# Layer 1 router logits computed on the Vector engine from token rows, with the context buffer reused for the router weights

A Trainium2 kernel in raw Bass, reviewed for correctness before it was run.

## The reference

~~~python
import numpy as np
import jax
import jax.numpy as jnp
def _softmax(x, axis=-1):
    return jax.nn.softmax(x, axis=axis)
def _gelu(x):
    return jax.nn.gelu(x, approximate=True)
def _silu(x):
    return jax.nn.silu(x)
def _sigmoid(x):
    return jax.nn.sigmoid(x)
def _layernorm(x, axis=-1, eps=1e-05):
    m = jnp.mean(x, axis=axis, keepdims=True)
    v = jnp.var(x, axis=axis, keepdims=True)
    return (x - m) / jnp.sqrt(v + eps)
def _scatter_add(tgt, idx, src, axis=0):
    return tgt.at[idx].add(src)
def _segment_sum(src, seg, n):
    return jax.ops.segment_sum(src, seg, n)
kernel_name = 'mk_flamingo_gated_d2_seqx_r4_555cb6'
def setup_inputs(seed: int=0):
    np.random.seed(seed)
    _w = jnp.asarray
    def _rec_inputs():
        import jax
        import jax.numpy as jnp
        _rk = jax.random.key(seed)
        x = 7.22e-05 + 1 * jax.random.normal(jax.random.fold_in(_rk, 1), (1, 2048, 256), jnp.float32)
        _lenS = 2048 - jax.random.randint(jax.random.fold_in(_rk, 7), (1,), 0, max(1, 2048 // 4) + 1, jnp.int32)
        _lenS2 = 1601 - jax.random.randint(jax.random.fold_in(_rk, 8), (1,), 0, max(1, 1601 // 4) + 1, jnp.int32)
        _ctx_768P = jax.random.normal(jax.random.fold_in(_rk, 11), (1, 16, 192), jnp.float32)
        _ctx_768c = jax.random.dirichlet(jax.random.fold_in(_rk, 511), 0.3 * jnp.ones((16,), jnp.float32), (1, 1601))
        _ctx_768t = jnp.einsum('bsk,bkd->bsd', _ctx_768c, _ctx_768P)
        _ctx_768t = _ctx_768t * jax.lax.rsqrt(jnp.mean(jnp.square(_ctx_768t)) + 1e-12) * 0.953939
        ctx_768 = -0.000191848 + 0.999787 * (_ctx_768t + 0.3 * jax.random.normal(jax.random.fold_in(_rk, 611), (1, 1601, 192), jnp.float32))
        _g = jax.random.normal(jax.random.fold_in(_rk, 9001), (2, 2), jnp.float32)
        _g = jnp.sign(_g) * jnp.maximum(jnp.abs(_g), 1.0) + (_g == 0) * 1.0
        g_xattn = _g[0]
        g_ffn = _g[1]
        return (x, ctx_768, g_xattn, g_ffn)
    x, ctx_768, g_xattn, g_ffn = _rec_inputs()
    def _L0_xattn_setup():
        import jax, jax.numpy as jnp
        import numpy as np
        N_HEADS = 16
        key = jax.random.key(seed)
        ks = jax.random.split(key, 8)
        b, l, m = (8, 256, 256)
        d_embed, d_cross = (256, 192)
        s_q = 1.0 / np.sqrt(d_embed)
        s_kv = 1.0 / np.sqrt(d_cross)
        return {'x': jax.random.normal(ks[0], (b, l, d_embed), jnp.float32), 'y': jax.random.normal(ks[1], (b, m, d_cross), jnp.float32), 'Wq': jax.random.normal(ks[2], (d_embed, d_embed), jnp.float32) * s_q, 'bq': jax.random.normal(ks[3], (d_embed,), jnp.float32) * 0.01, 'Wkv': jax.random.normal(ks[4], (2 * d_embed, d_cross), jnp.float32) * s_kv, 'bkv': jax.random.normal(ks[5], (2 * d_embed,), jnp.float32) * 0.01, 'Wo': jax.random.normal(ks[6], (d_embed, d_embed), jnp.float32) * s_q, 'bo': jax.random.normal(ks[7], (d_embed,), jnp.float32) * 0.01}
    _L0_xattn_all = _L0_xattn_setup()
    _L0_xattn_in = {k: v for k, v in _L0_xattn_all.items() if k in ('Wq', 'bq', 'Wkv', 'bkv', 'Wo', 'bo')}
    del _L0_xattn_all
    def _L0_ffn_setup():
        import jax, jax.numpy as jnp
        import numpy as np
        B, S, H, F, E = (1, 512, 256, 512, 8)
        def _swiglu(x, wg, wu, wd):
            return jax.nn.silu(x @ wg.T) * (x @ wu.T) @ wd.T
        key = jax.random.key(seed)
        ks = jax.random.split(key, 8)
        sc = 1.0 / np.sqrt(H)
        scf = 1.0 / np.sqrt(F)
        return {'hidden_states': jax.random.normal(ks[0], (B, S, H), jnp.float32), 'gate_w': jax.random.normal(ks[1], (E, H), jnp.float32) * sc, 'shared_gate': jax.random.normal(ks[2], (F, H), jnp.float32) * sc, 'shared_up': jax.random.normal(ks[3], (F, H), jnp.float32) * sc, 'shared_down': jax.random.normal(ks[4], (H, F), jnp.float32) * scf, 'r_gate': jax.random.normal(ks[5], (E, F, H), jnp.float32) * sc, 'r_up': jax.random.normal(ks[6], (E, F, H), jnp.float32) * sc, 'r_down': jax.random.normal(ks[7], (E, H, F), jnp.float32) * scf}
    _L0_ffn_all = _L0_ffn_setup()
    _L0_ffn_in = {k: v for k, v in _L0_ffn_all.items() if k in ('gate_w', 'shared_gate', 'shared_up', 'shared_down', 'r_gate', 'r_up', 'r_down')}
    del _L0_ffn_all
    def _L1_xattn_setup():
        import jax, jax.numpy as jnp
        import numpy as np
        IMAGE_DIM = 256
        TEXT_DIM = 192
        NUM_HEADS = 16
        HEAD_DIM = IMAGE_DIM // NUM_HEADS
        key = jax.random.key(seed)
        ks = jax.random.split(key, 14)
        B, N, M = (4, 1024, 128)
        s_img = 1.0 / np.sqrt(IMAGE_DIM)
        s_txt = 1.0 / np.sqrt(TEXT_DIM)
        s_ff = 1.0 / np.sqrt(2 * IMAGE_DIM)
        return {'x': jax.random.normal(ks[0], (B, N, IMAGE_DIM), jnp.float32), 'y': jax.random.normal(ks[1], (B, M, TEXT_DIM), jnp.float32), 'Wq': jax.random.normal(ks[2], (IMAGE_DIM, IMAGE_DIM), jnp.float32) * s_img, 'bq': jax.random.normal(ks[3], (IMAGE_DIM,), jnp.float32) * s_img, 'Wk': jax.random.normal(ks[4], (TEXT_DIM, IMAGE_DIM), jnp.float32) * s_txt, 'bk': jax.random.normal(ks[5], (IMAGE_DIM,), jnp.float32) * s_txt, 'Wv': jax.random.normal(ks[6], (TEXT_DIM, IMAGE_DIM), jnp.float32) * s_txt, 'bv': jax.random.normal(ks[7], (IMAGE_DIM,), jnp.float32) * s_txt, 'W1': jax.random.normal(ks[8], (IMAGE_DIM, 2 * IMAGE_DIM), jnp.float32) * s_img, 'b1': jax.random.normal(ks[9], (2 * IMAGE_DIM,), jnp.float32) * s_img, 'W2': jax.random.normal(ks[10], (2 * IMAGE_DIM, IMAGE_DIM), jnp.float32) * s_ff, 'b2': jax.random.normal(ks[11], (IMAGE_DIM,), jnp.float32) * s_ff}
    _L1_xattn_all = _L1_xattn_setup()
    _L1_xattn_in = {k: v for k, v in _L1_xattn_all.items() if k in ('Wq', 'bq', 'Wk', 'bk', 'Wv', 'bv', 'W1', 'b1', 'W2', 'b2')}
    del _L1_xattn_all
    def _L1_ffn_setup():
        import jax, jax.numpy as jnp
        import numpy as np
        D_MODEL = 256
        N_EXPERTS = 8
        TOP_K = 2
        LN_EPS = 1e-05
        key = jax.random.key(seed)
        ks = jax.random.split(key, 8)
        B, S, d, E = (2, 512, D_MODEL, N_EXPERTS)
        f = 2 * d
        s_in = 0.02
        return {'x': jax.random.normal(ks[0], (B, S, d), jnp.float32), 'Wg': jax.random.normal(ks[1], (d, E), jnp.float32) * s_in, 'bg': jnp.zeros((E,), jnp.float32), 'W1': jax.random.normal(ks[2], (E, d, f), jnp.float32) * s_in, 'b1': jnp.zeros((E, f), jnp.float32), 'W2': jax.random.normal(ks[3], (E, f, d), jnp.float32) * s_in, 'b2': jnp.zeros((E, d), jnp.float32), 'gamma': jnp.ones((d,), jnp.float32), 'beta': jnp.zeros((d,), jnp.float32)}
    _L1_ffn_all = _L1_ffn_setup()
    _L1_ffn_in = {k: v for k, v in _L1_ffn_all.items() if k in ('Wg', 'bg', 'W1', 'b1', 'W2', 'b2', 'gamma', 'beta')}
    del _L1_ffn_all
    return {'x': x, 'ctx_768': ctx_768, 'g_xattn': g_xattn, 'g_ffn': g_ffn, 'L0_xattn_Wq': _L0_xattn_in['Wq'], 'L0_xattn_bq': _L0_xattn_in['bq'], 'L0_xattn_Wkv': _L0_xattn_in['Wkv'], 'L0_xattn_bkv': _L0_xattn_in['bkv'], 'L0_xattn_Wo': _L0_xattn_in['Wo'], 'L0_xattn_bo': _L0_xattn_in['bo'], 'L0_ffn_gate_w': _L0_ffn_in['gate_w'], 'L0_ffn_shared_gate': _L0_ffn_in['shared_gate'], 'L0_ffn_shared_up': _L0_ffn_in['shared_up'], 'L0_ffn_shared_down': _L0_ffn_in['shared_down'], 'L0_ffn_r_gate': _L0_ffn_in['r_gate'], 'L0_ffn_r_up': _L0_ffn_in['r_up'], 'L0_ffn_r_down': _L0_ffn_in['r_down'], 'L1_xattn_Wq': _L1_xattn_in['Wq'], 'L1_xattn_bq': _L1_xattn_in['bq'], 'L1_xattn_Wk': _L1_xattn_in['Wk'], 'L1_xattn_bk': _L1_xattn_in['bk'], 'L1_xattn_Wv': _L1_xattn_in['Wv'], 'L1_xattn_bv': _L1_xattn_in['bv'], 'L1_xattn_W1': _L1_xattn_in['W1'], 'L1_xattn_b1': _L1_xattn_in['b1'], 'L1_xattn_W2': _L1_xattn_in['W2'], 'L1_xattn_b2': _L1_xattn_in['b2'], 'L1_ffn_Wg': _L1_ffn_in['Wg'], 'L1_ffn_bg': _L1_ffn_in['bg'], 'L1_ffn_W1': _L1_ffn_in['W1'], 'L1_ffn_b1': _L1_ffn_in['b1'], 'L1_ffn_W2': _L1_ffn_in['W2'], 'L1_ffn_b2': _L1_ffn_in['b2'], 'L1_ffn_gamma': _L1_ffn_in['gamma'], 'L1_ffn_beta': _L1_ffn_in['beta']}
def reference(x, ctx_768, g_xattn, g_ffn, L0_xattn_Wq, L0_xattn_bq, L0_xattn_Wkv, L0_xattn_bkv, L0_xattn_Wo, L0_xattn_bo, L0_ffn_gate_w, L0_ffn_shared_gate, L0_ffn_shared_up, L0_ffn_shared_down, L0_ffn_r_gate, L0_ffn_r_up, L0_ffn_r_down, L1_xattn_Wq, L1_xattn_bq, L1_xattn_Wk, L1_xattn_bk, L1_xattn_Wv, L1_xattn_bv, L1_xattn_W1, L1_xattn_b1, L1_xattn_W2, L1_xattn_b2, L1_ffn_Wg, L1_ffn_bg, L1_ffn_W1, L1_ffn_b1, L1_ffn_W2, L1_ffn_b2, L1_ffn_gamma, L1_ffn_beta):
    import jax
    import jax.numpy as jnp
    def _L0_xattn_ref(x, y, Wq, bq, Wkv, bkv, Wo, bo):
        import jax, jax.numpy as jnp
        import numpy as np
        N_HEADS = 16
        b, l, d = x.shape
        m = y.shape[1]
        h = N_HEADS
        dh = d // h
        q = (jnp.einsum('bld,ed->ble', x, Wq) + bq).reshape(b, l, h, dh)
        kv = (jnp.einsum('bmc,ec->bme', y, Wkv) + bkv).reshape(b, m, h, 2 * dh)
        k, v = (kv[..., :dh], kv[..., dh:])
        scale = 1.0 / jnp.sqrt(jnp.asarray(dh, x.dtype))
        att = jax.nn.softmax(jnp.einsum('blhd,bmhd->blmh', q, k) * scale, axis=2)
        out = jnp.einsum('blmh,bmhd->blhd', att, v).reshape(b, l, d)
        return jnp.einsum('bld,ed->ble', out, Wo) + bo
    def _L0_ffn_ref(hidden_states, gate_w, shared_gate, shared_up, shared_down, r_gate, r_up, r_down):
        import jax, jax.numpy as jnp
        import numpy as np
        B, S, H, F, E = (1, 512, 256, 512, 8)
        def _swiglu(x, wg, wu, wd):
            return jax.nn.silu(x @ wg.T) * (x @ wu.T) @ wd.T
        b, s, h = hidden_states.shape
        x = hidden_states.reshape(-1, h)
        shared_out = _swiglu(x, shared_gate, shared_up, shared_down)
        logits = x @ gate_w.T
        top_id = jnp.argmax(logits, axis=-1)
        score = jax.nn.sigmoid(jnp.max(logits, axis=-1))
        xs = x * score[:, None]
        def body(acc, ws):
            wg, wu, wd, e = ws
            xe = jnp.where((top_id == e)[:, None], xs, 0.0)
            return (acc + _swiglu(xe, wg, wu, wd), None)
        acc0 = jnp.zeros_like(x)
        routed_out, _ = jax.lax.scan(body, acc0, (r_gate, r_up, r_down, jnp.arange(E)))
        return (shared_out + routed_out).reshape(b, s, h)
    def _L1_xattn_ref(x, y, Wq, bq, Wk, bk, Wv, bv, W1, b1, W2, b2):
        import jax, jax.numpy as jnp
        import numpy as np
        IMAGE_DIM = 256
        TEXT_DIM = 192
        NUM_HEADS = 16
        HEAD_DIM = IMAGE_DIM // NUM_HEADS
        B, N, _ = x.shape
        M = y.shape[1]
        q = (x @ Wq + bq).reshape(B, N, NUM_HEADS, HEAD_DIM)
        k = (y @ Wk + bk).reshape(B, M, NUM_HEADS, HEAD_DIM)
        v = (y @ Wv + bv).reshape(B, M, NUM_HEADS, HEAD_DIM)
        scale = 1.0 / np.sqrt(HEAD_DIM)
        scores = jnp.einsum('bnhd,bmhd->bhnm', q, k) * scale
        attn = jax.nn.softmax(scores, axis=-1)
        out = jnp.einsum('bhnm,bmhd->bnhd', attn, v).reshape(B, N, IMAGE_DIM)
        h = jax.nn.relu(out @ W1 + b1)
        return h @ W2 + b2
    def _L1_ffn_ref(x, Wg, bg, W1, b1, W2, b2, gamma, beta):
        import jax, jax.numpy as jnp
        import numpy as np
        D_MODEL = 256
        N_EXPERTS = 8
        TOP_K = 2
        LN_EPS = 1e-05
        logits = jnp.einsum('bsd,de->bse', x, Wg) + bg
        topk_vals, topk_idx = jax.lax.top_k(logits, TOP_K)
        topk_w = jax.nn.softmax(topk_vals, axis=-1)
        h = jax.nn.relu(jnp.einsum('bsd,edf->bsef', x, W1) + b1)
        eo = jnp.einsum('bsef,efd->bsed', h, W2) + b2
        sel = jnp.take_along_axis(eo, topk_idx[..., None], axis=2)
        mixed = jnp.sum(sel * topk_w[..., None], axis=2)
        y = mixed + x
        mu = jnp.mean(y, axis=-1, keepdims=True)
        var = jnp.mean(jnp.square(y - mu), axis=-1, keepdims=True)
        return gamma * (y - mu) * jax.lax.rsqrt(var + LN_EPS) + beta
    x = x + jnp.tanh(g_xattn[0]) * _L0_xattn_ref(_layernorm(x, axis=-1), ctx_768, L0_xattn_Wq, L0_xattn_bq, L0_xattn_Wkv, L0_xattn_bkv, L0_xattn_Wo, L0_xattn_bo)
    x = x + jnp.tanh(g_ffn[0]) * _L0_ffn_ref(_layernorm(x, axis=-1), L0_ffn_gate_w, L0_ffn_shared_gate, L0_ffn_shared_up, L0_ffn_shared_down, L0_ffn_r_gate, L0_ffn_r_up, L0_ffn_r_down)
    x = x + jnp.tanh(g_xattn[1]) * _L1_xattn_ref(_layernorm(x, axis=-1), ctx_768, L1_xattn_Wq, L1_xattn_bq, L1_xattn_Wk, L1_xattn_bk, L1_xattn_Wv, L1_xattn_bv, L1_xattn_W1, L1_xattn_b1, L1_xattn_W2, L1_xattn_b2)
    x = x + jnp.tanh(g_ffn[1]) * _L1_ffn_ref(_layernorm(x, axis=-1), L1_ffn_Wg, L1_ffn_bg, L1_ffn_W1, L1_ffn_b1, L1_ffn_W2, L1_ffn_b2, L1_ffn_gamma, L1_ffn_beta)
    return x
_drawn_inputs = setup_inputs
def setup_inputs(seed=0):
    import zlib
    import numpy as np
    out = dict(_drawn_inputs(seed))
    spreads = {'g_ffn': (-1.0, 0.2),
     'L1_ffn_bg': (0.0, 0.1),
     'L1_ffn_b1': (0.0, 0.1),
     'L1_ffn_b2': (0.0, 0.1),
     'L1_ffn_gamma': (1.0, 0.2),
     'L1_ffn_beta': (0.0, 0.1)}
    factors = {'L0_xattn_bq': 5.741, 'L0_xattn_bo': 2.877, 'L1_xattn_bq': 4.734, 'L1_xattn_bk': 8.0}
    for name, (base, spread) in spreads.items():
        noise = np.random.default_rng([zlib.crc32(name.encode()), seed]).standard_normal(out[name].shape)
        drawn = base * np.exp(spread * noise) if base else spread * noise
        out[name] = jnp.asarray(drawn.astype(out[name].dtype))
    for name, factor in factors.items():
        out[name] = (out[name] * factor).astype(out[name].dtype)
    return out
~~~

## The kernel before

This version passed the check below.

Parts that the change does not touch are left out, as marked.

~~~python
from contextlib import ExitStack
import concourse.bass as bass
from concourse import mybir
F32 = mybir.dt.float32
BF16 = mybir.dt.bfloat16
I32 = mybir.dt.int32
U32 = mybir.dt.uint32
ALU = mybir.AluOpType
ACT = mybir.ActivationFunctionType
AX = mybir.AxisListType
P = 128
S, D = 2048, 256
M, C = 1601, 192
H, DH = 16, 16
F, E = 512, 8
EPS = 1e-5
SCALE = 1.0 / DH ** 0.5
NT = S // P
KD = D // P
NC = -(-M // P)
MP = NC * P
CH = C // 2
QB = 512
NB = S // QB
TB = QB // P
HG = 4
NG = H // HG
KB = MP // 4
KLAST = M - 3 * KB
VW = 32
ROWS = 6 * DH
SHIFT = 3
STEPS = NG * NC * 2
SB = 3
PARTS = 3
RING = 6
ROWBUFS = 4
PIECES = 4
LAG = 2
KC = KB // 4
MW = (M - 1) // 4 + 1
SAFE = 40.0
KSLOT = [0, 1, 2, 0, 1, 0]
QSLOT = [0, 1, 2, 1, 2, 2]
RUNS = [(0, 0, 0, 3), (3, 0, 1, 2), (5, 0, 2, 1)]
NL = 2 * (S // P) // 4
# ... lines 47 to 55 left out
def build(nc, a, out):
    ctx = ExitStack()
    with ctx:
        def sb(name, shape, dt=F32):
            return ctx.enter_context(nc.sbuf_tensor(name, shape, dt))
        layers = [Layer(0), Layer(1)]
        k_img = [nc.dram_tensor(f"k_img{l}", [3, DH, H, MP], BF16).ap() for l in range(2)]
        q_img = [nc.dram_tensor(f"q_img{l}", [3, DH, H, S], BF16).ap() for l in range(2)]
        shift_dram = [nc.dram_tensor(f"shift{l}", [SHIFT, H, S], BF16).ap() for l in range(2)]
        xn_img = [nc.dram_tensor(f"xn_img{l.n}", [S, D], F32).ap() for l in layers]
        y_tok = [nc.dram_tensor(f"y_tok{l.n}", [3 * S + P, D], F32).ap() for l in layers]
        x = sb("x", [P, NT, D])
        xn = sb("xn", [P, NT, D])
        zero = sb("zero", [P, D])
        scales = sb("scales", [P, 2, NT])
        code, pad = sb("code", [P, 48]), sb("pad", [P, 48])
        dest, fetch = sb("dest", [P, 48], U32), sb("fetch", [P, 48], U32)
        iota_row, iota_turn = sb("iota_row", [P, P]), sb("iota_turn", [P, 2 * NT])
        own_row, pad_row = sb("own_row", [P, 2]), sb("pad_row", [P, 1])
        ctxT = sb("ctxT", [CH + 1, 2, MP])
        ident = sb("ident", [P, P])
        below = sb("below", [P, P])
        ones = sb("ones", [P, P])
        head_sum = sb("head_sum", [P, H])
        head_rows = sb("head_rows", [P, H], BF16)
        norms = [sb(f"norms{l}", [P, 8]) for l in range(2)]
        top2 = sb("top2", [P, 2])
        eb1 = sb("eb1", [P, E, 4])
        tops = sb("tops", [1, 4])
        unsafe = sb("unsafe", [P, 1], I32)
        iota8 = sb("iota8", [P, E])
        iota_tile = sb("iota_tile", [P, 48])
# ... lines 88 to 90 left out
        wq = wqkv[:, 0, :].rearrange("p (k d) -> p k d", d=D)
        wk = wqkv[0:CH + 1, 1, :].rearrange("p (k d) -> p k d", d=D)
        wv = wqkv[0:CH + 1, 2, :].rearrange("p (k d) -> p k d", d=D)
        bq = sb("bq", [P, KD])
        w1 = sb("w1", [P, KD, 2 * D])
# ... lines 96 to 126 left out
        PROBS = at
# ... lines 128 to 156 left out
        G = KD * F
# ... lines 158 to 164 left out
        DOWN_KEPT = (PROBS - at) // (4 * D)
# ... lines 166 to 174 left out
        for L in layers:
            at = 2 * 2 * NT * E
            in_tile[L.n], at = view(work, at, [L.slots, L.tiles + 1], BF16)
            token_in_tile[L.n], at = view(work, at, [L.slots, 2 * (L.tiles + 1)], BF16)
            in_row[L.n], at = view(work, at, [L.slots, P], BF16)
        diag = view(arena, 14 * G, [2, NT, P])[0]
        got = [view(arena, i * PROBS, [NT, D])[0] for i in range(2)]
        flat = lambda t: t.rearrange("p a b -> p (a b)")
        halves = lambda t: [t[:, k, :] for k in range(KD)]
        rxT = [[halves(t) for t in (hidT[:, 0:KD, :], hidT[:, KD:2 * KD, :], w1[:, :, :],
                                    flat(w2[:, :, :]).rearrange("p (k q) -> p k q", q=QB))],
               [[view(arena, PROBS + 4 * 2 * QB, [QB])[0], y_tmp]] * NB]
        at = 0
        rows_in = [None] * ROWBUFS
        rowsT = [None] * 2
        act_g = [None] * 2
        hT = [None] * 2
        rows_out = [None] * 2
        w_now = [[None] * 2, [None] * 2]
        for i in range(ROWBUFS):
            rows_in[i], at = view(work, at, [D])
        for i in range(2):
            rowsT[i], at = view(work, at, [KD, P])
            act_g[i], at = view(work, at, [4, P])
            hT[i], at = view(work, at, [4, P])
# ... lines 200 to 213 left out
        TS = 2 * NT
        lg = sb("lg", [P, NT, E])
        mx = sb("mx", [P, NT, 8])
        ix = sb("ix", [P, NT, 8], U32)
# ... lines 218 to 225 left out
        slotf = sb("slotf", [P, TS])
        slot, rank = sb("slot", [P, TS], I32), sb("rank", [P, TS], I32)
        rankf, startf = sb("rankf", [P, TS]), sb("startf", [P, TS])
        tilef = sb("tilef", [P, 48])
        tile_e = sb("tile_e", [P, 48], I32)
        gamma, beta = wqkv[:, 3, 0:D], wqkv[:, 3, D:2 * D]
        ps = ctx.enter_context(nc.psum_tensor("ps", [P, 8, 512], F32))
        sems = {}
        def sem(name):
            if name not in sems:
                sems[name] = nc.alloc_semaphore(name)
            return sems[name]
        def free_semaphores():
            nc.clear_and_free_semaphores(list(sems.values()))
            nc.all_engine_barrier()
            sems.clear()
        class Chain:
            def __init__(self, eng, name):
                self.eng, self.sem, self.n = eng, sem(name), 0
            def __call__(self, ins):
                self.n += 1
                ins.then_inc(self.sem, 1)
                self.eng.wait_ge(self.sem, self.n)
        def spread(ap, n):
            return ap.rearrange("(a n) -> a n", a=1).broadcast_to([P, n])
        kept = {}
        def keep(name):
            if name not in kept:
                kept[name] = nc.alloc_semaphore(name)
            return kept[name]
        s_x = [keep(f"x_in{b}") for b in range(NB)]
        s_zero, s_set, s_pads = keep("zero_set"), keep("consts_set"), keep("context_padded")
# ... lines 258 to 260 left out
        def load_wk(eng, l):
            for k in range(2):
                eng.dma_start(wk[0:CH, k, :], a[f"wk{l}"][k * CH:(k + 1) * CH, :]).then_inc(s_wk[l], 16)
            eng.dma_start(wk[CH:CH + 1, 1, :], a[f"bk{l}"].rearrange("(a n) -> a n", a=1)).then_inc(s_wk[l], 16)
        def load_wv(eng, l):
            for k in range(2):
                eng.dma_start(wv[0:CH, k, :], a[f"wv{l}"][k * CH:(k + 1) * CH, :]).then_inc(s_wv[l], 16)
            eng.dma_start(wv[CH:CH + 1, 1, :], a[f"bv{l}"].rearrange("(a n) -> a n", a=1)).then_inc(s_wv[l], 16)
        def project_k(l, ko, n, bank):
            for ki in range(2):
# ... lines 271 to 284 left out
        def load_k2(eng, l, g, done):
            rows = k_img[l].rearrange("j d h s -> (j d) h s")
            for i, kj, _, n in RUNS:
                eng.dma_start(k2[i * DH:(i + n) * DH, HG * g:HG * g + HG, :],
                              rows[kj * DH:(kj + n) * DH, HG * g:HG * g + HG, :]).then_inc(done, 16)
        def load_wq(eng, l):
            for k in range(KD):
# ... lines 292 to 311 left out
        def spread_ones(eng, done, n=1):
            eng.wait_ge(s_kones, 2 * n)
            eng.dma_start(k2[ROWS:ROWS + SHIFT, 1:H, :],
                          k2[ROWS:ROWS + SHIFT, 0:1, :].broadcast_to([SHIFT, H - 1, MP])).then_inc(done, 16)
        def consts_dve():
            nc.vector.memset(zero[:, :], 0.0).then_inc(s_zero, 1)
            nc.vector.memset(ctxT[0:CH, :, M:MP], 0.0)
            nc.vector.memset(ctxT[CH:CH + 1, 1, 0:M], 1.0)
            nc.vector.memset(ctxT[CH:CH + 1, 1, M:MP], 0.0).then_inc(s_pads, 1)
            nc.vector.memset(ones[:, :], 1.0).then_inc(s_set, 1)
            for l in range(2):
                nc.vector.memset(norms[l][:, :], 0.0).then_inc(s_set, 1)
        def consts_pool(pool):
# ... lines 325 to 342 left out
            nc.gpsimd.iota(iota_tile[:, :], pattern=[[P, 48]], base=0, channel_multiplier=0,
                           allow_small_or_imprecise_dtypes=True)
        def norm_root(step, n):
            for t in range(n):
                last = nc.vector.bn_aggr(mv[:, t, :], stats[:, t, :])
# ... lines 348 to 354 left out
            for _ in range(3):
                step(nc.vector.tensor_tensor(newton[:, 0:n], rstd[:, 0:n], rstd[:, 0:n], ALU.mult))
                step(nc.vector.tensor_tensor(newton[:, 0:n], newton[:, 0:n], var_h[:, 0:n], ALU.mult))
                step(nc.vector.scalar_tensor_tensor(out=rstd[:, 0:n], in0=newton[:, 0:n], scalar=1.5,
                                                    in1=rstd[:, 0:n], op0=ALU.add, op1=ALU.mult))
        def norm_rows(step, src, dst, n=TB):
            for t in range(n):
                last = nc.vector.bn_stats(stats[:, t, :], src(t))
# ... lines 363 to 367 left out
            return last
        def norm_scales(step, last, n, scale, shift):
            step(last)
            norm_root(step, n)
# ... lines 372 to 374 left out
        def layer(L):
            l = L.n
            NTL, T = L.tiles, L.slots
# ... lines 378 to 401 left out
            with nc.Block() as block:
                @block.sync
                def _(sp):
# ... lines 405 to 411 left out
                    if l == 0:
# ... lines 413 to 426 left out
                        for i, name in enumerate(["g_xattn", "g_ffn"]):
                            sp.dma_start(gates[:, 2 * i:2 * i + 2], spread(a[name], 2)).then_inc(s_gate, 16)
                        sp.wait_ge(s_zero, 1)
                        for i in range(2):
                            sp.dma_start(shift_dram[i].rearrange("r h s -> (r h) s").rearrange("a (n s) -> a n s", n=4),
                                         zero[0:SHIFT * H, 0:D].bitcast(BF16).unsqueeze(1)
                                         .broadcast_to([SHIFT * H, 4, 2 * D])).then_inc(s_sz, 16)
                        spread_ones(sp, s_k2[0])
                    if L.mlp:
# ... lines 436 to 440 left out
                    for i in range(2):
                        sp.dma_start(b2[:, i, :], spread(a[f"bo{l}"], D)).then_inc(s_w, 16)
                    sp.dma_start(rw[:, :, :], a[f"rw{l}"].rearrange("(k p) n -> p k n", p=P)).then_inc(s_rw, 16)
                    if l == 1:
                        sp.dma_start(rb[:, :], spread(a["rb1"], E)).then_inc(s_rw, 16)
                    for n in range(Q0):
                        store(n)
# ... lines 448 to 670 left out
            with nc.Block() as block:
# ... lines 672 to 724 left out
                def _(dve):
                    with asked(dve):
                        def head(h, first):
                            for t in range(NT):
                                dve.wait_ge(s_ms, t + 1 if first else h * NT + t + 1)
                                nc.vector.tensor_reduce(top_neg[:, t:t + 1], ps[:, 4 * (t % 2):4 * (t % 2) + 4, 0:MW],
                                                        AX.XY, ALU.max, negate=True).then_inc(s_mm, 1)
                            dve.wait_ge(s_mt, 1 if first else h + 1)
                            nc.vector.tensor_copy(max_full, ps[0:NT, 0, 0:P]).then_inc(s_mc, 1)
# ... lines 734 to 742 left out
                            nc.vector.tensor_tensor(max_parts[2], max_rest, max_parts[1], ALU.subtract
                                                    ).then_inc(s_mo, 1)
                        head(0, True)
                        with dve.Fori(1, H) as h:
                            head(h, False)
            s_qk, s_exp, s_pv, s_u = sem(f"scores{l}"), sem(f"exps{l}"), sem(f"pv{l}"), sem(f"pv_copied{l}")
            s_copy, s_inv = sem(f"pv_saved{l}"), sem(f"sums_inverted{l}")
            s_ends, s_img = sem(f"x_normed{l}"), sem(f"rows_in_dram{l}")
            s_full7, s_read7 = sem(f"bank7_full{l}"), sem(f"bank7_read{l}")
            s_on, s_oc = sem(f"o_normed{l}"), [sem(f"oT_in{l}_{i}") for i in range(2)]
            s_xup = [sem(f"x_updated{l}_{i}") for i in range(2)]
            s_ln = sem(f"moe_params_in{l}")
            s_e, s_se = sem(f"experts_in{l}"), sem(f"shared_in{l}")
            s_rt, s_rc, s_lg = sem(f"last_rows_turned{l}"), sem(f"last_rows_copied{l}"), sem(f"last_logits{l}")
            s_oh, s_cnt, s_tok = sem(f"onehot{l}"), sem(f"counts{l}"), sem(f"tokens_in_tiles{l}")
            s_row, s_list = sem(f"tokens_in_rows{l}"), sem(f"lists{l}")
            s_mx, s_ex, s_xs = sem(f"tops{l}"), sem(f"top_exp{l}"), sem(f"rows_scaled{l}")
            s_sg, s_sa, s_hm, s_sd, s_sy, s_sx = (sem(f"shared_up{l}"), sem(f"shared_act{l}"), sem(f"shared_hidden{l}"),
                                                  sem(f"shared_down{l}"), sem(f"shared_out{l}"), sem(f"shared_added{l}"))
            s_kp, s_kf, s_kh, s_ks, s_kn = (sem(f"k1_projected{l}"), sem(f"k1_full{l}"), sem(f"k1_high{l}"),
                                            sem(f"k1_squared{l}"), sem(f"k1_summed{l}"))
            s_kr, s_km, s_kl, s_kd = (sem(f"k1_rest{l}"), sem(f"k1_mid{l}"), sem(f"k1_low{l}"),
                                      [sem(f"k1_parts_out{l}_{i}") for i in range(2)])
            NO = 2 + (4 if L.mlp else 0)
            NU = NO + 3
            GP = 3
            def use(b, k):
                return (b - 1) * NU + k + 1
            def load_gate(eng, e):
                src = a["rg"] if l == 0 else a["ew1"]
                eng.dma_start(w_gate[l][:, e, :, :], src[e].rearrange("(k p) n -> p k n", p=P)).then_inc(s_e, 16)
            def load_up(eng, e):
                eng.dma_start(w_up[:, e, :, :], a["ru"][e].rearrange("(k p) n -> p k n", p=P)).then_inc(s_e, 16)
            def load_biases(eng, e):
                eng.dma_start(eb2[:, e, :], spread(a["eb2"][e], D)).then_inc(s_e, 16)
            def load_down(eng, e):
                src = a["rd"] if l == 0 else a["ew2"]
                eng.dma_start(w_down[:, e, :, :], src[e].rearrange("(k p) n -> p k n", p=P)).then_inc(s_e, 16)
            with nc.Block() as block:
                @block.tensor
                def _(pe):
                    def scores(b, w):
# ... lines 785 to 789 left out
                        for half in range(2):
                            u = 2 * w + half
                            buf = 2 * (u % SB)
                            last_read = u - SB if u >= SB else max(v for v in range(STEPS) if v % SB == u % SB) - STEPS
                            if not (b == 0 and u < SB):
                                pe.wait_ge(s_exp, b * STEPS + last_read + 1)
                            for j in range(2):
# ... lines 797 to 803 left out
                    def weigh(b, w):
                        g, c = divmod(w, NC)
                        pe.wait_ge(s_exp, b * STEPS + 2 * w + 2)
                        if c == 0 and not (b == 0 and g < 2):
                            pe.wait_ge(s_u, b * NG + g - 1)
                            if b and g == 1:
                                pe.wait_ge(s_read7, use(b, NO - 1))
                            if b and g == 3:
                                pe.wait_ge(s_read7, use(b, NU - 1))
                        for j in range(HG):
                            last = nc.tensor.matmul(ps[j * VW:(j + 1) * VW, 6 + g % 2, :], v_aug[:, c, HG * g + j, :],
# ... lines 815 to 847 left out
                    def turn(b, k, out):
                        for t in range(TB):
                            last = nc.tensor.transpose(out[:, t * P:(t + 1) * P],
                                                       xn[:, b * TB + t, k * P:(k + 1) * P], ident[:, :])
                        return last
                    def logits(b, out):
                        for t in range(TB):
                            for k in range(KD):
                                last = nc.tensor.matmul(out[:, t * E:(t + 1) * E], rxT[l][b][k][:, t * P:(t + 1) * P],
                                                        rw[:, k, :], start=(k == 0), stop=(k == KD - 1),
                                                        skip_group_check=True)
                        return last
                    def route(b, w):
                        if w == 30:
                            pe.wait_ge(s_u, b * NG + 2)
                            pe.wait_ge(s_ends, b)
                            turn(b - 1, 0, ps[:, 7, :]).then_inc(s_full7, 1)
                        elif w == 32:
                            pe.wait_ge(s_read7, use(b, NO))
                            turn(b - 1, 1, ps[:, 7, :]).then_inc(s_full7, 1)
                        elif w == 34:
                            pe.wait_ge(s_read7, use(b, NO + 1))
                            logits(b - 1, ps[:, 7, :]).then_inc(s_full7, 1)
                    pe.wait_ge(s_rw, 16 * (1 + l))
                    for b in range(NB):
                        for w in range(NG * NC):
                            scores(b, w)
                            n = b * NG * NC + w - LAG
                            if n >= 0:
                                weigh(*divmod(n, NG * NC))
                            if b:
                                tail(b, w)
                                route(b, w)
                    for w in range(NG * NC - LAG, NG * NC):
                        weigh(NB - 1, w)
                    def last_turn():
                        pe.wait_ge(s_ends, NB)
                        pe.wait_ge(s_u, NB * NG - 1)
                        for k in range(KD):
                            last = turn(NB - 1, k, ps[:, 5 + k, :])
                        last.then_inc(s_rt, 1)
                    def last_logits():
                        pe.wait_ge(s_rc, KD)
                        logits(NB - 1, ps[:, 5, :]).then_inc(s_lg, 1)
                    def counts():
                        pe.wait_ge(s_oh, NB)
# ... lines 894 to 913 left out
                    def shared_down(b):
                        if b == 0:
                            pe.wait_ge(s_read7, use(NB, NO - 1))
                        for t in range(TB):
                            n = TB * b + t
# ... lines 919 to 1066 left out
                def _(dve):
                    tg = tgate[:, l:l + 1]
                    chain = Chain(dve, f"route_chain{l}")
                    def step(_):
                        dve.drain()
                    def group(b, g):
# ... lines 1073 to 1080 left out
                        if g >= 2 or not (b == 0):
                            dve.wait_ge(s_oc[g % 2], (b * (NG // 2) + g // 2) * 16 * HG)
                        nc.vector.tensor_tensor(o_norm[:, g % 2, :], pv_sb, sums, ALU.mult).then_inc(s_on, 1)
                        dve.drain()
                    def tail(b, now, first_group=None):
                        group(now, NG - 1)
                        k = 0
                        own = L.mlp and b == NB
                        if L.mlp:
                            for f in range(4):
                                dve.wait_ge(s_full7, use(b, k))
                                nc.vector.tensor_scalar(hidT[:, f, :], ps[:, f if own else 7, :], b1[:, f:f + 1], 0.0,
                                                        ALU.add, ALU.max).then_inc(s_read7, 1)
                                k += 1
                        for pair in range(2):
                            dve.wait_ge(s_full7, use(b, k))
                            nc.vector.tensor_tensor(y_tmp.rearrange("p (t d) -> p t d", d=D),
                                                    ps[:, 4 + 2 * pair:6 + 2 * pair, 0:D] if own else
                                                    ps[:, 7, :].rearrange("p (t d) -> p t d", d=D), b2[:, :, :],
                                                    ALU.add).then_inc(s_read7, 1)
                            dve.wait_ge(s_read7, use(b, k))
                            rows = x[:, now * TB + 2 * pair:now * TB + 2 * pair + 2, :]
                            nc.vector.scalar_tensor_tensor(out=rows, in0=y_tmp.rearrange("p (t d) -> p t d", d=D),
                                                           scalar=tg, in1=rows, op0=ALU.mult,
                                                           op1=ALU.add).then_inc(s_xup[pair], 1)
                            dve.wait_ge(s_xup[pair], now + 1)
                            k += 1
                        if first_group is not None:
                            group(first_group, 0)
                        def tile(tensor):
                            return lambda t: tensor[:, now * TB + t, :]
                        norm_rows(step, tile(x), tile(xn)).then_inc(s_ends, 1)
                    def turned(b):
                        for k in range(KD):
                            dve.wait_ge(s_full7, use(b + 1, NO + k))
                            nc.vector.tensor_copy(rxT[l][b][k], ps[:, 7, :]).then_inc(s_read7, 1)
                    def route(b):
                        ts = range(b * TB, (b + 1) * TB)
                        rows = slice(b * TB, (b + 1) * TB)
                        if b < NB - 1:
                            dve.wait_ge(s_full7, use(b + 1, NO + 2))
                        else:
                            dve.wait_ge(s_lg, 1)
                        got_logits = ps[:, 7 if b < NB - 1 else 5, 0:TB * E].rearrange("p (t e) -> p t e", e=E)
                        if l == 0:
                            last = nc.vector.tensor_copy(lg[:, rows, :], got_logits)
                        else:
                            last = nc.vector.tensor_tensor(lg[:, rows, :], got_logits,
                                                           rb[:, :].unsqueeze(1).broadcast_to([P, TB, E]), ALU.add)
                        if b < NB - 1:
                            last.then_inc(s_read7, 1)
                        step(last)
                        for t in ts:
                            last = nc.vector.max(mx[:, t, :], lg[:, t, :])
                        step(last)
                        for t in ts:
                            last = nc.vector.max_index(ix[:, t, :], mx[:, t, :], lg[:, t, :])
                        step(last)
                        if l == 1:
                            nc.vector.tensor_tensor(wts[:, 2, rows], mx[:, rows, 1], mx[:, rows, 0], ALU.subtract)
                        step(nc.vector.tensor_copy(ixf[:, rows, :], ix[:, rows, :]))
                        for k in range(L.top):
                            for t in ts:
                                last = nc.vector.tensor_scalar(oh[:, k * NT + t, :], iota8[:, :], ixf[:, t, k:k + 1],
                                                               None, ALU.is_equal)
                                if k == 0 and t == ts[0]:
                                    last.then_inc(s_mx, 1)
                        last.then_inc(s_oh, 1)
                    dve.wait_ge(s_rw, 16 * (1 + l))
                    for b in range(NB):
                        if b == 0:
                            group(b, 0)
                        else:
                            tail(b, b - 1, b)
                        group(b, 1)
                        if b:
                            turned(b - 1)
                            route(b - 1)
                        group(b, 2)
                    tail(NB, NB - 1)
                    route(NB - 1)
                    dve.wait_ge(s_ex, 1)
                    chain(nc.vector.tensor_scalar(wts[:, 1, :], wts[:, 0, :], 1.0, None, ALU.add))
                    chain(nc.vector.reciprocal(wts[:, 2, :], wts[:, 1, :]))
                    if l == 1:
                        chain(nc.vector.tensor_tensor(wts[:, 1, :], wts[:, 0, :], wts[:, 2, :], ALU.mult))
                    else:
                        for t in range(NT):
                            last = nc.vector.tensor_scalar(xn[:, t, :], xn[:, t, :], wts[:, 2, t:t + 1], None, ALU.mult)
                        last.then_inc(s_xs, 1)
                    dve.wait_ge(s_cnt, 1)
                    before = ps[:, 5, 0:T * E].rearrange("p (t e) -> p t e", e=E)
# ... lines 1173 to 1176 left out
                    while step_ < T:
                        nc.vector.tensor_copy(scan[1 - i][:, 0:step_, :], scan[i][:, 0:step_, :])
                        chain(nc.vector.tensor_tensor(scan[1 - i][:, step_:T, :], scan[i][:, step_:T, :],
                                                      scan[i][:, 0:T - step_, :], ALU.add))
                        i, step_ = 1 - i, 2 * step_
                    incl, other = scan[i], scan[1 - i]
                    chain(nc.vector.tensor_scalar(padi[:, 0, :], incl[:, T - 1, :], float(P - 1), None, ALU.add))
                    chain(nc.vector.tensor_scalar(padi[:, 1, :], padi[:, 0, :], 7, 7, ALU.logical_shift_right,
                                                  ALU.logical_shift_left))
# ... lines 1186 to 1248 left out
                    else:
                        for b in range(GP, NB):
                            for f in range(4):
                                shared_hidden(b, f)
                            for t in range(TB):
                                n = TB * b + t
                                dve.wait_ge(s_sd, n + 1)
                                nc.vector.scalar_tensor_tensor(out=x[:, n, :], in0=ps[:, (7, 4)[n % 2], 0:D],
                                                               scalar=tgate[:, 2:3], in1=x[:, n, :], op0=ALU.mult,
                                                               op1=ALU.add).then_inc(s_sy, 1)
                        places()
                        for n in range(4):
# ... lines 1261 to 1270 left out
                        nc.vector.tensor_reduce(norms[1][0:KC, 0:4],
                                                ps[0:KC, 3, 0:4 * 4 * H].rearrange("p (n x) -> p n x", n=4),
                                                AX.X, ALU.max)
                @block.sync
                def _(sp):
                    def gather_heads(b, g):
                        later = g == 0 and not (b == 0)
                        sp.wait_ge(s_on, b * NG + g + 1)
                        if later:
                            sp.wait_ge(s_xup[1], b)
                        for j in range(HG):
                            h = HG * g + j
                            sp.dma_start(oT[(h % 8) * DH:(h % 8 + 1) * DH, h // 8, :],
                                         o_norm[j * VW:j * VW + DH, g % 2, :]).then_inc(s_oc[g % 2], 16)
                    def over_group(g):
                        if l == 0 and g < 3:
                            src, dst = a[("sg", "su", "sd")[g]], (g_shared, u_shared, d_shared)[g]
                            sp.dma_start(dst, src.rearrange("(k p) n -> p k n", p=P)).then_inc(s_se, 16)
                        elif l == 1 and g < 3:
                            for e in ((0, 1, 2), (3, 4, 5), (6, 7))[g]:
                                load_gate(sp, e)
                    for i in range(PARTS):
                        sp.wait_ge(s_po[i], stored(i, len(items)))
                    for g in range(1, NG):
                        load_q2(sp, 0, g)
                        load_k2(sp, l, g, s_k2[g])
                    def store_rows(b):
                        sp.dma_start(xn_img[l].rearrange("(p t) d -> p t d", p=P)[:, b * TB:(b + 1) * TB, :],
                                     xn[:, b * TB:(b + 1) * TB, :]).then_inc(s_img, 16)
                    for b in range(NB):
                        if b:
                            gather_heads(b - 1, NG - 1)
                        for g in range(NG):
                            sp.wait_ge(s_qk, b * STEPS + 2 * NC * (g + 1))
# ... lines 1305 to 1308 left out
                            if g < NG - 1:
                                gather_heads(b, g)
                            if l == 1 and b and g == 1:
                                sp.wait_ge(s_ends, b)
                                store_rows(b - 1)
# ... lines 1314 to 1339 left out
                    else:
                        for e in range(E):
                            load_down(sp, e)
                            load_biases(sp, e)
                        sp.dma_start(eb1[:, :, :].rearrange("p e f -> p (e f)"), a["eb1"]).then_inc(s_e, 16)
                        sp.dma_start(gamma, spread(a["gamma"], D)).then_inc(s_ln, 16)
                        sp.dma_start(beta, spread(a["beta"], D)).then_inc(s_ln, 16)
                        sp.wait_ge(s_ends, NB)
                        store_rows(NB - 1)
# ... lines 1349 to 1378 left out
            with nc.Block() as block:
# ... lines 1380 to 1507 left out
                def _(dve):
# ... lines 1509 to 1512 left out
                    def hidden(i):
                        if l == 0:
# ... lines 1515 to 1517 left out
                            nc.vector.tensor_tensor(hT[i % 2], act_g[i % 2], ps[:, 3 + 2 * (i % 2), :]
                                                    .rearrange("p (f n) -> p f n", n=P), ALU.mult).then_inc(s_h, 1)
                        else:
                            e = dve.value_load(tile_e[0:1, i:i + 1], min_val=0, max_val=E - 1)
# ... lines 1522 to 1524 left out
                            nc.vector.tensor_tensor(act_g[i % 2], ps[:, 2 + 2 * (i % 2), :]
                                                    .rearrange("p (f n) -> p f n", n=P),
                                                    eb1[:, bass.ds(e, 1), :].rearrange("p a f -> p (a f)").unsqueeze(2)
                                                    .broadcast_to([P, 4, P]), ALU.add).then_inc(s_ga, 1)
                    def copy_up(i):
                        e = dve.value_load(tile_e[0:1, i:i + 1], min_val=0, max_val=E - 1)
# ... lines 1531 to 1549 left out
                    if l == 1:
                        nc.vector.tensor_scalar(gamma, gamma, tg, None, ALU.mult)
                        nc.vector.tensor_scalar(beta, beta, tg, None, ALU.mult).then_inc(s_gb, 1)
                    copy_rows(0)
                    if l == 0:
# ... lines 1555 to 1597 left out
                def _(pool):
# ... lines 1599 to 1607 left out
                    for i in range(NTL):
# ... lines 1609 to 1613 left out
                        nc.gpsimd.indirect_dma_start(
                            out=y_tok[l], out_offset=bass.IndirectOffsetOnAxis(ap=dest[:, i:i + 1], axis=0),
                            in_=rows_out[i % 2], in_offset=None).then_inc(s_st[i % 2], 16)
                        if l == 1 and i < NT:
                            if i == 0:
                                pool.wait_ge(s_gb, 1)
                            nc.gpsimd.tensor_tensor(x[:, i, :], x[:, i, :], beta, ALU.add).then_inc(s_xb, 1)
                    if l == 0:
                        ones_row(pool, 2)
# ... lines 1623 to 1626 left out
def layout(inputs, np):
    t = {k: np.asarray(v) for k, v in inputs.items()}
    kv = t["L0_xattn_Wkv"].reshape(H, 2, DH, C)
    bkv = t["L0_xattn_bkv"].reshape(H, 2, DH)
    swap = lambda w: np.ascontiguousarray(np.swapaxes(w, -1, -2))
    flat = np.ascontiguousarray
    col = lambda b: flat(b.reshape(-1, P).T)
    turn = lambda w: flat(np.swapaxes(w.reshape(w.shape[:-1] + (H, DH)), -1, -2)).reshape(w.shape)
    return {
        "x": flat(t["x"]), "ctxT": swap(t["ctx_768"][0]), "g_xattn": t["g_xattn"], "g_ffn": t["g_ffn"],
        "wq0": turn(swap(t["L0_xattn_Wq"])), "bq0": col(turn(t["L0_xattn_bq"])),
        "wk0": turn(swap(kv[:, 0].reshape(D, C))), "wv0": swap(kv[:, 1].reshape(D, C)),
        "bk0": turn(flat(bkv[:, 0]).reshape(D)), "bv0": flat(bkv[:, 1]).reshape(D),
        "wo": swap(t["L0_xattn_Wo"]), "bo0": t["L0_xattn_bo"],
        "rw0": swap(t["L0_ffn_gate_w"]),
        "sg": swap(t["L0_ffn_shared_gate"]), "su": swap(t["L0_ffn_shared_up"]), "sd": swap(t["L0_ffn_shared_down"]),
        "rg": swap(t["L0_ffn_r_gate"]), "ru": swap(t["L0_ffn_r_up"]), "rd": swap(t["L0_ffn_r_down"]),
        "wq1": turn(t["L1_xattn_Wq"]), "bq1": col(turn(t["L1_xattn_bq"])), "wk1": turn(t["L1_xattn_Wk"]),
        "bk1": turn(t["L1_xattn_bk"]),
        "wv1": t["L1_xattn_Wv"], "bv1": t["L1_xattn_bv"], "w1": t["L1_xattn_W1"], "b1": col(t["L1_xattn_b1"]),
        "w2": t["L1_xattn_W2"], "bo1": t["L1_xattn_b2"],
        "rw1": t["L1_ffn_Wg"], "rb1": t["L1_ffn_bg"], "ew1": t["L1_ffn_W1"], "eb1": flat(t["L1_ffn_b1"].reshape(E * 4, P).T),
        "ew2": t["L1_ffn_W2"], "eb2": t["L1_ffn_b2"], "gamma": t["L1_ffn_gamma"], "beta": t["L1_ffn_beta"],
    }
def kernel(**inputs):
    import numpy as np
    import concourse.bacc as bacc
    from concourse.bass_utils import run_bass_kernel_spmd
    nc = bacc.Bacc("TRN2", target_bir_lowering=False, num_devices=1)
    arrays = {f"in_{k}": v for k, v in layout(inputs, np).items()}
    aps = {k[3:]: nc.dram_tensor(k, v.shape, mybir.dt.from_np(v.dtype), kind="ExternalInput").ap()
           for k, v in arrays.items()}
    out = nc.dram_tensor("out_x", (1, S, D), F32, kind="ExternalOutput").ap()
    build(nc, aps, out)
    r = run_bass_kernel_spmd(nc, [arrays], core_ids=[0])
    return r.results[0]["out_x"]
~~~

## The change

For the first three token blocks of layer 1, the change removes the PE transposes, the PSUM bank 7 round trips and the small router matmuls. The router matrix is stored as one row per expert and broadcast to all partitions, into the space of the context tensor, which is no longer needed by then. The Vector engine multiplies the normalised rows by each expert's row and sums along the free dimension, half of the experts after group 1 and half after group 2. Layer 0 and the last block of layer 1 keep the matmul path, and the bank 7 use count per block shrinks to match.

~~~diff
--- before.py
+++ after.py
@@ -71,9 +71,9 @@
         code, pad = sb("code", [P, 48]), sb("pad", [P, 48])
         dest, fetch = sb("dest", [P, 48], U32), sb("fetch", [P, 48], U32)
         iota_row, iota_turn = sb("iota_row", [P, P]), sb("iota_turn", [P, 2 * NT])
         own_row, pad_row = sb("own_row", [P, 2]), sb("pad_row", [P, 1])
-        ctxT = sb("ctxT", [CH + 1, 2, MP])
+        ctxT = sb("ctxT", [P, 2, MP])
         ident = sb("ident", [P, P])
         below = sb("below", [P, P])
         ones = sb("ones", [P, P])
         head_sum = sb("head_sum", [P, H])
@@ -183,8 +183,11 @@
         halves = lambda t: [t[:, k, :] for k in range(KD)]
         rxT = [[halves(t) for t in (hidT[:, 0:KD, :], hidT[:, KD:2 * KD, :], w1[:, :, :],
                                     flat(w2[:, :, :]).rearrange("p (k q) -> p k q", q=QB))],
                [[view(arena, PROBS + 4 * 2 * QB, [QB])[0], y_tmp]] * NB]
+        over_ctx = ctxT[:, :, :].rearrange("p k m -> p (k m)")
+        router_rows, at = view(over_ctx, 0, [E, D])
+        router_prod, at = view(over_ctx, at, [TB, D])
         at = 0
         rows_in = [None] * ROWBUFS
         rowsT = [None] * 2
         act_g = [None] * 2
@@ -234,8 +237,10 @@
         def sem(name):
             if name not in sems:
                 sems[name] = nc.alloc_semaphore(name)
             return sems[name]
+        def only(needed, name):
+            return sem(name) if needed else None
         def free_semaphores():
             nc.clear_and_free_semaphores(list(sems.values()))
             nc.all_engine_barrier()
             sems.clear()
@@ -751,8 +756,9 @@
             s_full7, s_read7 = sem(f"bank7_full{l}"), sem(f"bank7_read{l}")
             s_on, s_oc = sem(f"o_normed{l}"), [sem(f"oT_in{l}_{i}") for i in range(2)]
             s_xup = [sem(f"x_updated{l}_{i}") for i in range(2)]
             s_ln = sem(f"moe_params_in{l}")
+            s_rr = only(l == 1, "router_rows_in")
             s_e, s_se = sem(f"experts_in{l}"), sem(f"shared_in{l}")
             s_rt, s_rc, s_lg = sem(f"last_rows_turned{l}"), sem(f"last_rows_copied{l}"), sem(f"last_logits{l}")
             s_oh, s_cnt, s_tok = sem(f"onehot{l}"), sem(f"counts{l}"), sem(f"tokens_in_tiles{l}")
             s_row, s_list = sem(f"tokens_in_rows{l}"), sem(f"lists{l}")
@@ -763,9 +769,9 @@
                                             sem(f"k1_squared{l}"), sem(f"k1_summed{l}"))
             s_kr, s_km, s_kl, s_kd = (sem(f"k1_rest{l}"), sem(f"k1_mid{l}"), sem(f"k1_low{l}"),
                                       [sem(f"k1_parts_out{l}_{i}") for i in range(2)])
             NO = 2 + (4 if L.mlp else 0)
-            NU = NO + 3
+            NU = NO + (3 if l == 0 else 0)
             GP = 3
             def use(b, k):
                 return (b - 1) * NU + k + 1
             def load_gate(eng, e):
@@ -876,9 +882,10 @@
                             if n >= 0:
                                 weigh(*divmod(n, NG * NC))
                             if b:
                                 tail(b, w)
-                                route(b, w)
+                                if l == 0:
+                                    route(b, w)
                     for w in range(NG * NC - LAG, NG * NC):
                         weigh(NB - 1, w)
                     def last_turn():
                         pe.wait_ge(s_ends, NB)
@@ -1113,22 +1120,34 @@
                     def turned(b):
                         for k in range(KD):
                             dve.wait_ge(s_full7, use(b + 1, NO + k))
                             nc.vector.tensor_copy(rxT[l][b][k], ps[:, 7, :]).then_inc(s_read7, 1)
+                    def logits(b, es):
+                        rows = slice(b * TB, (b + 1) * TB)
+                        if b == 0 and es[0] == 0:
+                            dve.wait_ge(s_rr, 16)
+                        for e in es:
+                            step(nc.vector.tensor_tensor(router_prod, xn[:, rows, :], router_rows[:, e, :].unsqueeze(1)
+                                                         .broadcast_to([P, TB, D]), ALU.mult))
+                            last = nc.vector.tensor_reduce(lg[:, rows, e], router_prod, AX.X, ALU.add)
+                        step(last)
                     def route(b):
                         ts = range(b * TB, (b + 1) * TB)
                         rows = slice(b * TB, (b + 1) * TB)
-                        if b < NB - 1:
+                        by_rows = l == 1 and b < NB - 1
+                        if by_rows:
+                            pass
+                        elif b < NB - 1:
                             dve.wait_ge(s_full7, use(b + 1, NO + 2))
                         else:
                             dve.wait_ge(s_lg, 1)
-                        got_logits = ps[:, 7 if b < NB - 1 else 5, 0:TB * E].rearrange("p (t e) -> p t e", e=E)
+                        got_logits = lg[:, rows, :] if by_rows else ps[:, 7 if b < NB - 1 else 5, 0:TB * E].rearrange("p (t e) -> p t e", e=E)
                         if l == 0:
                             last = nc.vector.tensor_copy(lg[:, rows, :], got_logits)
                         else:
                             last = nc.vector.tensor_tensor(lg[:, rows, :], got_logits,
                                                            rb[:, :].unsqueeze(1).broadcast_to([P, TB, E]), ALU.add)
-                        if b < NB - 1:
+                        if l == 0 and b < NB - 1:
                             last.then_inc(s_read7, 1)
                         step(last)
                         for t in ts:
                             last = nc.vector.max(mx[:, t, :], lg[:, t, :])
@@ -1152,12 +1171,17 @@
                             group(b, 0)
                         else:
                             tail(b, b - 1, b)
                         group(b, 1)
-                        if b:
+                        if b and l == 0:
                             turned(b - 1)
                             route(b - 1)
+                        elif b:
+                            logits(b - 1, range(E // 2))
                         group(b, 2)
+                        if b and l == 1:
+                            logits(b - 1, range(E // 2, E))
+                            route(b - 1)
                     tail(NB, NB - 1)
                     route(NB - 1)
                     dve.wait_ge(s_ex, 1)
                     chain(nc.vector.tensor_scalar(wts[:, 1, :], wts[:, 0, :], 1.0, None, ALU.add))
@@ -1288,8 +1312,10 @@
                             sp.dma_start(dst, src.rearrange("(k p) n -> p k n", p=P)).then_inc(s_se, 16)
                         elif l == 1 and g < 3:
                             for e in ((0, 1, 2), (3, 4, 5), (6, 7))[g]:
                                 load_gate(sp, e)
+                    if l == 1:
+                        sp.dma_start(router_rows.rearrange("p e d -> p (e d)"), spread(a["rt1"], E * D)).then_inc(s_rr, 16)
                     for i in range(PARTS):
                         sp.wait_ge(s_po[i], stored(i, len(items)))
                     for g in range(1, NG):
                         load_q2(sp, 0, g)
@@ -1644,9 +1670,9 @@
         "wq1": turn(t["L1_xattn_Wq"]), "bq1": col(turn(t["L1_xattn_bq"])), "wk1": turn(t["L1_xattn_Wk"]),
         "bk1": turn(t["L1_xattn_bk"]),
         "wv1": t["L1_xattn_Wv"], "bv1": t["L1_xattn_bv"], "w1": t["L1_xattn_W1"], "b1": col(t["L1_xattn_b1"]),
         "w2": t["L1_xattn_W2"], "bo1": t["L1_xattn_b2"],
-        "rw1": t["L1_ffn_Wg"], "rb1": t["L1_ffn_bg"], "ew1": t["L1_ffn_W1"], "eb1": flat(t["L1_ffn_b1"].reshape(E * 4, P).T),
+        "rw1": t["L1_ffn_Wg"], "rt1": swap(t["L1_ffn_Wg"]).reshape(E * D), "rb1": t["L1_ffn_bg"], "ew1": t["L1_ffn_W1"], "eb1": flat(t["L1_ffn_b1"].reshape(E * 4, P).T),
         "ew2": t["L1_ffn_W2"], "eb2": t["L1_ffn_b2"], "gamma": t["L1_ffn_gamma"], "beta": t["L1_ffn_beta"],
     }
 def kernel(**inputs):
     import numpy as np
~~~

## The check

The check is the build for the chip, then a run in the instruction-level simulator with its race detector on. The run must end, and the outputs must be finite and agree with the reference within bounds. The ways it can end:

A. it passes
B. a data race: two accesses to the same memory (SBUF, PSUM or DRAM) that nothing orders, a PSUM bank conflict among them
C. a semaphore race: a wait that different increments can meet, or an increment or clear that is not ordered with a wait and can change what the wait sees
D. deadlock or hang: instructions wait on each other for ever, whether the build finds the cycle, the simulator stops, or the run times out
E. NaN or inf turns up in an output or on the way
F. wrong values: finite, but they differ from the reference by more than the check allows
G. a read of memory that was never written or still holds another tile's data, or an access out of bounds
H. the build refuses the kernel: no space, an operand or instruction that the hardware rules do not allow, or a check of the builder such as low-precision accumulation
I. the chip stops the program with an error

## The review, before the run

**Reuse of `ctxT`.** `over_ctx` has 2 × 1664 = 3328 floats per partition. `router_rows` takes 2048 and `router_prod` 1024, so 3072 fit. Offsets count F32 elements, as `DOWN_KEPT = (PROBS - at) // (4 * D)` implies. Widening to `[P, 2, MP]` costs no space, because a 97-partition tensor already reserves its bytes on all partitions. The visible accesses to `ctxT` name their partitions (`ctxT[0:CH, ...]`, `ctxT[CH:CH + 1, ...]`).

The earlier readers are the K and V projections. The visible PE loop of layer 1's main block has only scores, weigh and tail work. The new DMA is at the top of that block, two Block boundaries after the layer's first block. It relies on the barrier at a Block's end, as the surrounding code appears to.

**Router rows into DVE.** The DMA adds 16 to `s_rr`. `if b == 0 and es[0] == 0: dve.wait_ge(s_rr, 16)` runs in the first call, `logits(0, range(4))`, before any read. `s_rr` exists only for layer 1, and only layer 1 code names it.

**`xn` into `logits`.** `norm_rows` writes `xn` at the end of `tail(b, b - 1, b)`. `group(b, 1)` follows and ends with `dve.drain()`, so the rows have landed. Another reader is `store_rows`, which only reads.

**`router_prod`, the least trusted place.** The product is drained before the reduce reads it, through `step(nc.vector.tensor_tensor(router_prod, ...))`. The next expert's product then overwrites the buffer with no drain after `tensor_reduce`. This is write-after-read on one in-order engine. The Trainium skill's VectorE page says the next op does not start until the pipe empties, and its stale-data warning is about read-after-write. Values are safe. Only a detector that also demands a wait for same-engine write-after-read would object. The `dve.drain()` that ends `group` has no visible read-after-write to serve, so some doubt remains.

**`lg`.** The reduces write strided columns `lg[:, rows, e]`, shape [P, 4], from [P, 4, 256] over X. `step(last)` drains both halves before `route` adds `rb` in place, and that add is drained before `max`.

**Bank 7 counts.** In layer 1, NO = 6 and NU is now 6.
- PE and DVE make four hidden uses and two pair uses per block, so `use(b, k)` = 6(b − 1) + k + 1 matches on both sides.
- `route(b, w)` on PE, `turned` on DVE and the `s_read7` increment in `route` are all skipped for layer 1.
- `weigh` at g = 3 waits for `use(b, NU - 1)` = 6b, the same value as at g = 1, and it is reached.
- The last tail ends at `use(4, 5)` = 24.
- Group 3 overwrites bank 7 only after `s_u` reaches 4b + 2, so group 1 has been copied out.
- Layer 0 keeps NU = NO + 3 and its old order.

**Last block.** With `b == NB - 1`, `by_rows` is false. The code waits for `s_lg` and reads bank 5. `rw` and `rxT[1]` still serve that path.

**Deadlock.** The new DVE work waits only for `s_rr`, whose DMA is issued before any wait in that SP block. PE needs `s_u` from groups 0 and 1 for its group 3, and from groups up to 2 for the next block's group 0. All of those come before or independently of the second logits half.

**Layout and numerics.** `swap(Wg).reshape(E * D)` gives [e, d] order, matching `router_rows[:, e, :]`. The sum over d of xn[p, t, d] × Wg[d, e] is the reference logit, and `rb` is added once. Everything is fp32, so a top-2 choice could change only at gaps near rounding. Router rows fill all 128 partitions and the product is written before it is read, so nothing uninitialised is used.

**Build rules.** The broadcast operand has the form already used for `rb`, and both SBUF inputs start at partition 0. The source DMA is the same `spread` used for `gamma`.

Chances: A 0.78, B 0.11, C 0.02, D 0.02, E 0.01, F 0.02, G 0.01, H 0.03, I 0.00.

Forecast: A

## The result

The version failed with a data race.

~~~text
RaceCondition: Single-core race (core 0)
WRITE(ctxT) without proper synchronization with prior op READ(ctxT) which is DVE instruction #719, but this WRITE is only synchronized with DVE instructions through #718.
Prior Instruction I-18437 : DVE TensorReduce out=[dt.float32@lg_set:[[128, 128], [8, 4]]] in=[dt.float32@ctxT_set+2048:[[3328, 128], [256, 4], [1, 256]]] op=AluOpType.add axis=AxisListType.X 
Current Instruction I-18438 : DVE TensorTensor out=[dt.float32@ctxT_set+2048:[[3328, 128], [1, 1024]]] in=[dt.float32@xn_set:[[4096, 128], [1, 1024]], dt.float32@ctxT_set+256:[[3328, 128], [0, 4], [1, 256]]] op=AluOpType.mult 
~~~

## The repair

A later version passed the same check. Against the failing version:

~~~diff
--- before.py
+++ after.py
@@ -1122,20 +1122,19 @@
                             dve.wait_ge(s_full7, use(b + 1, NO + k))
                             nc.vector.tensor_copy(rxT[l][b][k], ps[:, 7, :]).then_inc(s_read7, 1)
                     def logits(b, es):
                         rows = slice(b * TB, (b + 1) * TB)
                         if b == 0 and es[0] == 0:
                             dve.wait_ge(s_rr, 16)
                         for e in es:
                             step(nc.vector.tensor_tensor(router_prod, xn[:, rows, :], router_rows[:, e, :].unsqueeze(1)
                                                          .broadcast_to([P, TB, D]), ALU.mult))
-                            last = nc.vector.tensor_reduce(lg[:, rows, e], router_prod, AX.X, ALU.add)
-                        step(last)
+                            step(nc.vector.tensor_reduce(lg[:, rows, e], router_prod, AX.X, ALU.add))
                     def route(b):
                         ts = range(b * TB, (b + 1) * TB)
                         rows = slice(b * TB, (b + 1) * TB)
                         by_rows = l == 1 and b < NB - 1
                         if by_rows:
                             pass
                         elif b < NB - 1:
                             dve.wait_ge(s_full7, use(b + 1, NO + 2))
                         else:
~~~

## Why

**The lines.** The fault is in the expert loop of `logits`:

`step(nc.vector.tensor_tensor(router_prod, xn[:, rows, :], router_rows[:, e, :].unsqueeze(1)`
`last = nc.vector.tensor_reduce(lg[:, rows, e], router_prod, AX.X, ALU.add)`

There is one `router_prod` buffer, and every trip uses it. `step` issues `dve.drain()` after the multiply, so the reduce is ordered after the product it reads. Nothing follows the reduce inside the loop. `step(last)` stands after the loop and covers only what comes after the last trip. The next trip's multiply therefore overwrites `router_prod` with no drain or wait since the reduce that reads it.

**Matching the message.** The offsets printed by the tool count elements. `router_prod` starts after E × D = 8 × 256 = 2048 floats, which is `ctxT_set+2048`.
- The prior instruction is the reduce that writes `lg_set` at offset 0 with step 8 and count 4. This is expert 0 for the four tiles of block 0.
- The current instruction reads `xn_set` at offset 0 and the router row at `ctxT_set+256`, which is 1 × 256. This is expert 1 of block 0.

The pair is thus the boundary between trips e = 0 and e = 1 in the first call, `logits(0, range(4))`. It is the first place where the pattern can occur.

The order of events is: product 0, drain, reduce 0 (DVE #719), product 1. The last drain before product 1 stands before the reduce. That is why the tool says that the write is "only synchronized with DVE instructions through #718". The drain after product 1 comes too late to order its own write.

Each call handles four experts and so has three such boundaries. Layer 1 makes two calls for each of three blocks, giving 18 unordered pairs. Between calls, `step(last)` supplies the missing drain.

**The repair.** The line that cures it is

`step(nc.vector.tensor_reduce(lg[:, rows, e], router_prod, AX.X, ALU.add))`

The drain after each reduce ends that reduce's read before the next multiply can write. It adds real ordering, so it does more than silence the check. Removing `step(last)` plays no part in the cure: the last trip's reduce is now drained inside the loop, so the outer drain would be redundant. `route` still finds its logits landed.

That hunk is the whole difference shown between the failing version and the one that passed. The rest of the change, including the reuse of `ctxT`, the new semaphore, the bank 7 counts and the row layout, therefore stood as written.

**Not settled.** The tool stopped on the missing order. No run shows whether the failing version's values would have been wrong.

## On a chip

Nothing shown settles whether a chip would give wrong logits here. The Trainium skill's VectorE page ("VectorE: DVE Perf Modes") measures stale data for a same-engine read after a write, and says that a following op which is not held starts before the earlier one has finished; it reports no case of a later op overwriting what an earlier op is still reading. The checker's objection is certain, while harm on silicon is unproven.

## The review in hindsight

The review named the right buffer and the right pair of instructions, called it the least trusted place, and then forecast A with B at 0.11. The condition it stated was right: "Only a detector that also demands a wait for same-engine write-after-read would object." The step that went wrong is the weight given to that condition. The check runs with a race detector on, so whether that detector makes this demand was the whole question, and it was left at a guess.

The support given for "Values are safe" was also partial. The skill page's statement that the next op waits for the pipe to empty is followed there by a sentence that an op which is not held starts earlier. Under the page's model, nothing visible holds the second multiply, since every operand starts at partition 0.

The code already held a precedent. In `tail`, `y_tmp` is written, read by `scalar_tensor_tensor`, and written again for the next pair. `dve.wait_ge(s_xup[pair], now + 1)` stands at the end of every pair, inside the loop, and so orders that reuse on the same engine. The review even observed that the drain ending `group` "has no visible read-after-write to serve", but took from that clue no more than "some doubt".

## What to carry to other kernels

When a loop reuses one scratch buffer on one engine, check both directions: the read after the write within a trip, and the next trip's write after this trip's read. In this explicitly synchronised kernel the race detector wanted a drain or wait on the Vector engine for the second direction as well; program order on that engine did not count. A drain placed after the loop comes too late for the reuse between trips.
